# A change to a kernel

A Trainium2 kernel in Tile for eight cores. Each change is traced through the code before it is run; then its result is given, and at the end why.

## The inputs

From the reference program:

~~~python
kernel_name = 'mk_seq_preln_d1_jaxref_r8_0cb931'
~~~

The reference program's inputs, by name, type and shape, before any split over the cores:

~~~text
L0_attn_x: bfloat16 [4, 512, 128]
L0_attn_W_B: bfloat16 [128, 128]
L0_attn_b_B: bfloat16 [128]
L0_attn_W_C: bfloat16 [128, 128]
L0_attn_b_C: bfloat16 [128]
L0_attn_W_dt1: bfloat16 [128, 32]
L0_attn_b_dt1: bfloat16 [32]
L0_attn_W_dt2: bfloat16 [32, 128]
L0_attn_b_dt2: bfloat16 [128]
L0_attn_omega_base: bfloat16 [128]
L0_attn_D: bfloat16 [128]
L0_attn_W_out: bfloat16 [128, 128]
L0_attn_b_out: bfloat16 [128]
L0_ffn_Wr: bfloat16 [8, 128]
L0_ffn_W1: bfloat16 [8, 512, 128]
L0_ffn_W2: bfloat16 [8, 128, 512]
L0_ffn_W3: bfloat16 [8, 512, 128]
~~~

## The kernel

This version passes the check below.

~~~python
import math
import concourse.bass as bass
from concourse import mybir
from concourse.libnrt import PhysicalAddress, get_dma_mask_from_physical, logical_to_physical_core_id
ACT = mybir.ActivationFunctionType
ALU = mybir.AluOpType
AX = mybir.AxisListType
ET = mybir.EngineType
F32 = mybir.dt.float32
BF = mybir.dt.bfloat16
FH = mybir.dt.float16
I32 = mybir.dt.int32
GROUPS = [list(range(8))]
RANKS = ("core_a", "core_b", "hbm")
MAGIC = 12582912.0
NE = 8
CAP = 72
NS = 7 * CAP
GR = 3 * CAP // 2
def input_shard_spec():
    return {
        "L0_attn_x": (("core_a", "core_b"), None, None),
        "L0_ffn_W1": (RANKS, None, None),
        "L0_ffn_W2": (RANKS, None, None),
        "L0_ffn_W3": (RANKS, None, None),
    }
def kernel(tc, ins, outs):
    nc = tc.nc
    out = outs[0]
    P = 128
    def row(name):
        return ins[name][:].rearrange("(o n) -> o n", o=1)
    with tc.tile_pool(name="c", bufs=1) as cp, tc.tile_pool(name="w", bufs=4) as wp, \
            tc.tile_pool(name="ps", bufs=2, space=bass.MemoryType.PSUM) as pp, \
            tc.tile_pool(name="p1", bufs=1, space=bass.MemoryType.PSUM) as p1, \
            tc.manual_schedule(engines={ET.PE, ET.DVE, ET.Activation, ET.Pool, ET.SP}):
        def ps(tag, dt=F32):
            t = pp.tile([P, 512], F32, name="ps_" + tag, tag=tag)
            return t if dt == F32 else t[:].bitcast(dt)
        mm = nc.tensor.matmul
        def add(o, l, r):
            mm(o, l, r, start=False, stop=True, skip_group_check=True)
        def load(t, src):
            nc.sync.dma_start(out=t, in_=src)
        def col(name):
            return ins[name][:].rearrange("(n o) -> n o", o=1)
        xt = cp.tile([P, 2, 2, P], BF, name="xt")
        load(xt[:], ins["L0_attn_x"][0].rearrange("(c p t) d -> p c t d", c=2, p=P))
        wd1 = cp.tile([P, 32], BF, name="wd1")
        load(wd1[:], ins["L0_attn_W_dt1"][:, :])
        wz = cp.tile([P, 2, P], BF, name="wz")
        nc.vector.memset(wz[:], 0.0)
        bz = cp.tile([P, 1], BF, name="bz")
        nc.vector.memset(bz[:], 0.0)
        nc.vector.memset(bz[32:33, :], 1.0)
        load(wz[0:32, 0], ins["L0_attn_W_dt2"][:, :])
        load(bz[0:32, :], col("L0_attn_b_dt1"))
        load(wz[32:33, 0], row("L0_attn_b_dt2"))
        load(wz[32:33, 1], row("L0_attn_b_B"))
        rows = cp.tile([1, 3, P], BF, name="rows")
        load(rows[:, 0], row("L0_attn_omega_base"))
        wb = cp.tile([P, P], BF, name="wb")
        load(wb[:], ins["L0_attn_W_B"][:, :])
        w13 = cp.tile([P, 2, 4, P], BF, name="w13")
        load(w13[:, 0], ins["L0_ffn_W1"][0].rearrange("(p b) d -> p b d", p=P))
        wr = cp.tile([NE, P], BF, name="wr")
        load(wr[:], ins["L0_ffn_Wr"][:, :])
        load(w13[:, 1], ins["L0_ffn_W3"][0].rearrange("(p b) d -> p b d", p=P))
        dcol = cp.tile([P, 2], BF, name="dcol")
        load(dcol[:, 0:1], col("L0_attn_D"))
        wo = cp.tile([P, P], BF, name="wo")
        load(wo[:], ins["L0_attn_W_out"][:, :])
        wc = cp.tile([P, P], BF, name="wc")
        load(wc[:], ins["L0_attn_W_C"][:, :])
        load(rows[:, 1], row("L0_attn_b_C"))
        w2n = cp.tile([P, 512], BF, name="w2n")
        load(w2n[:], ins["L0_ffn_W2"][0])
        load(rows[:, 2], row("L0_attn_b_out"))
        load(dcol[:, 1:2], col("L0_attn_b_out"))
        scr = cp.tile([P, 2], F32, name="scr")
        hpi = cp.tile([P, 1], F32, name="hpi")
        nc.vector.memset(hpi[:], math.pi / 2)
        ncap = cp.tile([1, 1], F32, name="ncap")
        nc.vector.memset(ncap[:], -float(CAP))
        nc.scalar.preload_act_table_set("natural_log_exp_and_others")
        eps = cp.tile([P, 1], F32, name="eps")
        nc.vector.memset(eps[:], 1e-5)
        nhalf = cp.tile([P, 2], F32, name="nhalf")
        nc.vector.memset(nhalf[:], -0.5)
        zer = cp.tile([1, 512], BF, name="zer")
        nc.vector.memset(zer[:], 0.0)
        win = cp.tile([P, 2, P], FH, name="win")
        zero = cp.tile([P, 512], FH, name="zero")
        nc.vector.memset(zero[:], 0.0)
        onb = cp.tile([P, 256], BF, name="onb")
        nc.gpsimd.memset(onb[:], 1.0)
        onh = cp.tile([P, P], FH, name="onh")
        def diag(name, dt, one, n=P):
            t = cp.tile([P, P], dt, name=name)
            nc.gpsimd.affine_select(out=t[0:n, 0:n], in_=one[0:n, 0:n], pattern=[[-1, n]], base=0, channel_multiplier=1,
                                    compare_op=ALU.is_equal, fill=0.0)
            return t
        idb = diag("idb", BF, onb)
        nc.gpsimd.memset(onh[:], 1.0)
        idh = diag("idh", FH, onh)
        def ramp(j, base):
            nc.gpsimd.affine_select(out=win[:, j], in_=onh[:], pattern=[[1, P]], base=base, channel_multiplier=-1,
                                    compare_op=ALU.is_ge, fill=0.0)
        strict, tri = win[:, 0], win[:, 1]
        ramp(0, -1)
        ramp(1, 0)
        def rsqrt(v, name):
            ve = cp.tile([P, 2], F32, name=name + "e")
            nc.vector.tensor_scalar(out=ve[:], in0=v, scalar1=1e-5, scalar2=None, op0=ALU.add)
            y = cp.tile([P, 2], F32, name=name)
            nc.gpsimd.tensor_tensor(out=y[:], in0=ve[:], in1=nhalf[:], op=ALU.pow)
            return y
        idle = p1.tile([P, 512], F32, name="idle")
        def busy(n, w=128, first=False, at=None):
            for _ in range(n):
                mm((idle if at is None else at)[:, 256:256 + w], onb[:, 0:P], onb[:, 0:1].to_broadcast([P, w]), start=first, stop=True, skip_group_check=True)
        busy(1, 256, True)
        pid = nc.partition_id(engines=[ET.DVE, ET.PE])
        half = pid % 2
        def own(a, j):
            return a[:, j].rearrange("p t f -> p (t f)")[:, bass.ds(half * P, P)]
        w13T = cp.tile([P, 2, 512], BF, name="w13T")
        w2T = cp.tile([P, 512], BF, name="w2T")
        wall13 = cp.tile([P, NE, 2, 512], BF, name="wall13")
        wall2 = cp.tile([P, NE, 512], BF, name="wall2")
        def wtrans(j):
            pt = ps("t", BF) if j == 0 else p1.tile([P, 512], F32, name="wt", tag="m")[:].bitcast(BF)
            for b in range(4):
                src = w13[:, j, b] if j < 2 else w2n[:].rearrange("d (f b) -> d b f", b=4)[:, b]
                nc.tensor.transpose(pt[:, b * P:(b + 1) * P], src, idb[:])
            return pt[:, 0:512]
        busy(4, 256)
        busy(1)
        pv = ps("h", BF)
        nc.tensor.transpose(pv[0:32, 0:P], wd1[:], idb[:])
        wd1T = cp.tile([32, P], BF, name="wd1T")
        nc.scalar.copy(out=wd1T[:], in_=pv[0:32, 0:P])
        busy(2, 256)
        pw = ps("h")
        mm(pw[:, 0:P], wd1T[:], wz[0:32, 0], start=True, stop=True)
        w12 = cp.tile([P, P], FH, name="w12")
        busy(2, 256)
        mv = cp.tile([P, 4, 2], F32, name="mv")
        xn = cp.tile([P, 2, 2, P], FH, name="xn")
        xnT = cp.tile([P, 2, 2, P], FH, name="xnT")
        st = cp.tile([P, 4, 6], F32, name="st")
        rstd = []
        for c in range(2):
            for k in (2 * c, 2 * c + 1):
                nc.vector.bn_stats(out=st[:, k], in_=xt[:, c, k % 2])
            for k in (2 * c, 2 * c + 1):
                nc.vector.bn_aggr(out=mv[:, k], in_=st[:, k])
            lv = cp.tile([P, 2], F32, name=f"lv{c}")
            nc.scalar.activation(out=lv[:], in_=mv[:, 2 * c:2 * c + 2, 1], func=ACT.Ln, bias=eps[:])
            rstd.append(cp.tile([P, 2], F32, name=f"r{c}"))
            nc.scalar.activation(out=rstd[c][:], in_=lv[:], func=ACT.Exp, scale=-0.5)
        nc.scalar.preload_act_table(ACT.Softplus)
        cc_ = tc.collective(replica_groups=GROUPS, shared_outs=[wall13[:], wall2[:]], sems=3)
        cc = cc_.__enter__()
        sw = cc.sems
        iot = cp.tile([P, NS], FH, name="iot")
        nc.gpsimd.iota(iot[:], pattern=[[1, NS]], base=1, channel_multiplier=0, allow_small_or_imprecise_dtypes=True)
        sid = cp.tile([P, 5], F32, name="sid")
        nc.gpsimd.iota(sid[:, 0:1], pattern=[[0, 1]], base=1, channel_multiplier=1, allow_small_or_imprecise_dtypes=True)
        nc.gpsimd.iota(sid[:, 1:5], pattern=[[GR, 4]], base=CAP + 1, channel_multiplier=1, allow_small_or_imprecise_dtypes=True)
        brow = cp.tile([1, 7], FH, name="brow")
        nc.gpsimd.iota(brow[:], pattern=[[-CAP, 7]], base=6 * CAP + 1, channel_multiplier=0, allow_small_or_imprecise_dtypes=True)
        zbs = []
        def normal(c):
            for t in range(2):
                k = 2 * c + t
                nc.vector.tensor_scalar(out=xn[:, c, t], in0=xt[:, c, t], scalar1=mv[:, k, 0:1], scalar2=rstd[c][:, t:t + 1],
                                        op0=ALU.subtract, op1=ALU.mult)
                nc.tensor.transpose(pts[c][:, t * P:(t + 1) * P], xn[:, c, t], idh[:])
        def flip(c):
            nc.vector.tensor_copy(out=xnT[:, c].rearrange("p t f -> p (t f)"), in_=pts[c][:, 0:256])
        def bias(c):
            zbs.append(ps("z"))
            mm(zbs[c][:].rearrange("p (k t s) -> p k t s", k=2, t=2), bz[:].to_broadcast([P, P]),
               wz[:].unsqueeze(2).to_broadcast([P, 2, 2, P]), start=True, stop=True)
        pts = [ps("t", FH), ps("t", FH)]
        bias(0)
        normal(0)
        nc.vector.tensor_copy(out=w12[:], in_=pw[:, 0:P])
        pom = ps("h")
        mm(pom[:, 0:P], onb[0:1, 0:P], rows[:, 0], start=True, stop=True)
        normal(1)
        flip(0)
        omc = cp.tile([P, P], FH, name="omc")
        nc.vector.tensor_scalar(out=omc[:], in0=pom[:, 0:P], scalar1=1.0 / (2 * math.pi), scalar2=None, op0=ALU.mult)
        flip(1)
        wst = cp.tile([NE, 6], F32, name="wst")
        wmv = cp.tile([NE, 2], F32, name="wmv")
        wrc = cp.tile([NE, P], FH, name="wrc")
        cs = cp.tile([P, 2, 2, 2, P], FH, name="cs")
        prd = cp.tile([P, 2, 2, 2, P], FH, name="prd")
        dw = cp.tile([P, 2, 2, P], FH, name="dw")
        con = cp.tile([P, 2, 2, P], FH, name="con")
        dt = cp.tile([P, 2, 2, P], FH, name="dt")
        kk = cp.tile([P, 2, 256], F32, name="kk")
        rr = cp.tile([P, 2, 2, P], F32, name="rr")
        ra = cp.tile([P, 2, 2, P], F32, name="ra")
        def content(c, t):
            nc.vector.tensor_tensor(out=con[:, c, t], in0=zbs[c][:, 256 + t * P:256 + (t + 1) * P], in1=xn[:, c, t], op=ALU.mult)
        for c in range(2):
            if c:
                bias(1)
            zb = zbs[c]
            for t in range(2):
                add(zb[:, t * P:(t + 1) * P], xnT[:, c, t], w12[:])
            for t in range(2):
                add(zb[:, (2 + t) * P:(3 + t) * P], xnT[:, c, t], wb[:])
            nc.scalar.activation(out=dt[:, c].rearrange("p t s -> p (t s)"), in_=zb[:, 0:256], func=ACT.Softplus)
        pt1 = wtrans(0)
        pt3 = wtrans(1)
        nc.scalar.activation(out=scr[:, 1:2], in_=dt[:, 1, 0, 0:1], func=ACT.Silu)
        diagD = cp.tile([P, P], BF, name="diagD")
        nc.gpsimd.tensor_tensor(out=diagD[:], in0=idb[:], in1=dcol[:, 0:1].to_broadcast([P, P]), op=ALU.mult)
        xnTf = xnT[:].rearrange("p c t f -> p (c t f)")
        xtf = xt[:].rearrange("p c t f -> p (c t f)")
        phs = []
        def phase(c):
            ph = ps("h")
            phs.append(ph)
            phv = ph[:, 0:256].rearrange("p (t s) -> p t s", t=2)
            if c:
                for t in range(2):
                    mm(phv, onh[:], dw[:, 0, t].unsqueeze(1).to_broadcast([P, 2, P]), start=t == 0, stop=True, skip_group_check=True)
            mm(phv, tri, dw[:, c, 0].unsqueeze(1).to_broadcast([P, 2, P]), start=c == 0, stop=True, skip_group_check=True)
            add(ph[:, 0:P], strict, dw[:, c, 1])
            add(ph[:, P:256], tri, dw[:, c, 1])
        def rnd(c):
            nc.vector.tensor_scalar(out=kk[:, c], in0=phs[c][:, 0:256], scalar1=MAGIC, scalar2=MAGIC, op0=ALU.add, op1=ALU.subtract)
        def rem(c):
            nc.vector.tensor_tensor(out=rr[:, c].rearrange("p t s -> p (t s)"), in0=phs[c][:, 0:256], in1=kk[:, c], op=ALU.subtract)
        def mag(c):
            nc.vector.tensor_scalar(out=ra[:, c].bitcast(I32), in0=rr[:, c].bitcast(I32), scalar1=0x7FFFFFFF, scalar2=None, op0=ALU.bitwise_and)
        for c in range(2):
            nc.vector.tensor_tensor(out=dw[:, c], in0=dt[:, c], in1=omc[:].unsqueeze(1).to_broadcast([P, 2, P]), op=ALU.mult)
            phase(c)
            if c == 0:
                nc.vector.tensor_copy(out=w13T[:, 0], in_=pt1)
        pp1 = ps("t", BF)
        nc.tensor.transpose(pp1[:, 0:P], wo[:], idb[:])
        for j in range(2):
            nc.tensor.transpose(pp1[:, (j + 1) * P:(j + 2) * P], own(xt, j), idb[:])
        pcT = ps("t")
        mm(pcT[:, 0:256], rows[:, 1], onb[0:1, 0:256], start=True, stop=True)
        for j in range(2):
            add(pcT[:, j * P:(j + 1) * P], wc[:], own(xnT, j))
        pys = [idle]
        def py_prep(j):
            pv = pys[j][:, 0:P]
            mm(pys[j][:], onh[:], zero[:], start=True, stop=True)
            add(pv, onb[0:1, 0:P], rows[:, 2])
            add(pv, idb[:], own(xt, j))
            add(pv, own(xnT, j), diagD[:])
        py_prep(0)
        rnd(0)
        hold = cp.tile([P, 1], F32, name="hold")
        nc.gpsimd.tensor_copy(out=hold[:], in_=dw[:, 1, 0, 0:1])
        inc = [cc.remote_dma_broadcast_einops(wall13[:, :, 0], w13T[:, 0], remote_sem=sw[0], repeat="R p f -> S p R f")]
        nc.vector.bn_stats(out=wst[:], in_=wr[:])
        rem(0)
        nc.vector.bn_aggr(out=wmv[:], in_=wst[:])
        nc.gpsimd.tensor_scalar(out=wrc[:], in0=wr[:], scalar1=wmv[:, 0:1], scalar2=None, op0=ALU.subtract)
        rnd(1)
        mag(0)
        rem(1)
        content(0, 0)
        mag(1)
        content(0, 1)
        for c in range(2):
            nc.scalar.activation(out=cs[:, c, :, 1], in_=rr[:, c], func=ACT.Sin, scale=6.283185)
            if c == 0:
                CT = cp.tile([P, 256], F32, name="CT")
                nc.scalar.copy(out=CT[:], in_=pcT[:, 0:256])
            nc.scalar.activation(out=cs[:, c, :, 0], in_=ra[:, c], func=ACT.Sin, scale=-6.283185, bias=hpi[:])
        nc.scalar.copy(out=w13T[:, 1], in_=pt3)
        inc.append(cc.remote_dma_broadcast_einops(wall13[:, :, 1], w13T[:, 1], remote_sem=sw[1], repeat="R p f -> S p R f"))
        pmem = [ps("z"), ps("z")]
        pp2 = ps("h", FH)
        pys.append(ps("h"))
        nc.tensor.transpose(pp2[:, 0:NE], wrc[:], idh[0:NE, 0:NE])
        wrT = cp.tile([P, 3, NE], FH, name="wrT")
        nc.scalar.copy(out=wrT[:, 0], in_=pp2[:, 0:NE])
        wxT = cp.tile([P, 3, P], BF, name="wxT")
        nc.scalar.copy(out=wxT[:].rearrange("p k f -> p (k f)"), in_=pp1[:, 0:384])
        py_prep(1)
        busy(1, 256, True, pmem[0])
        busy(3, 256, at=pmem[0])
        wsel = win[:].rearrange("p b m -> p (b m)")[:, bass.ds(half * P, P)]
        def products(c):
            for t in range(2):
                nc.vector.tensor_tensor(out=prd[:, c, t], in0=cs[:, c, t], in1=con[:, c, t].unsqueeze(1).to_broadcast([P, 2, P]), op=ALU.mult)
        def gain(j, w, c, t):
            mm(pmem[j][:, 0:256], w, prd[:, c, t].rearrange("p k s -> p (k s)"), start=(c, t) == (0, 0), stop=(c, t) == (j, 1))
        products(0)
        for t in range(2):
            content(1, t)
        gain(0, tri, 0, 0)
        gain(0, wsel, 0, 1)
        gain(1, onh[:], 0, 0)
        gain(1, onh[:], 0, 1)
        products(1)
        gain(1, tri, 1, 0)
        gain(1, wsel, 1, 1)
        u = cp.tile([P, 2, 2, P], BF, name="u")
        retT = cp.tile([P, 2, P], BF, name="retT")
        prT = []
        def weigh(j):
            nc.vector.tensor_tensor(out=u[:, j].rearrange("p k s -> p (k s)"), in0=pmem[j][:, 0:256],
                                    in1=cs[:, j].rearrange("p t k s -> p (t k s)")[:, bass.ds(half * 256, 256)], op=ALU.mult)
        def turn(j):
            prT.append(ps("t"))
            mm(prT[j][:, 0:P], u[:, j, 0], idb[:], start=True, stop=False)
            mm(prT[j][:, 0:P], u[:, j, 1], idb[:], start=False, stop=True)
        weigh(0)
        nc.vector.tensor_tensor(out=wrT[:, 1], in0=wrT[:, 0], in1=dcol[:, 0:1].to_broadcast([P, NE]), op=ALU.mult)
        weigh(1)
        turn(0)
        pp3 = ps("h")
        mm(pp3[:, 0:NE], wxT[:, 0], wrT[:, 0], start=True, stop=True)
        nc.scalar.copy(out=wrT[:, 2], in_=pp3[:, 0:NE])
        pl = ps("z")
        mm(pl[:, 0:16].rearrange("p (t e) -> p t e", t=2), dcol[:, 1:2].to_broadcast([P, P]), wrT[:, 0].unsqueeze(1).to_broadcast([P, 2, NE]), start=True, stop=True)
        for j in range(2):
            add(pl[:, j * NE:(j + 1) * NE], wxT[:, 1 + j], wrT[:, 0])
            add(pl[:, j * NE:(j + 1) * NE], own(xnT, j), wrT[:, 1])
        turn(1)
        pt4 = wtrans(2)
        nc.scalar.copy(out=w2T[:], in_=pt4)
        inc.append(cc.remote_dma_broadcast_einops(wall2[:], w2T[:], remote_sem=sw[2], repeat="R p f -> S p R f"))
        for k in range(2):
            cc.wait_inc(sw[k], inc[k], acquire=[wall13[:, :, k]])
        cc.wait_inc(sw[2], inc[2], acquire=[wall2[:]])
        cc_.__exit__(None, None, None)
        acc = p1.tile([P, 512], F32, name="acc", tag="m")
        acc0, accr = idle[:, 256:512], acc[:, 0:256]
        dum = ps("z")
        busy(1, 256, True, dum)
        st2 = cp.tile([P, 2, 6], F32, name="st2")
        mv2 = cp.tile([P, 2, 2], F32, name="mv2")
        for j in range(2):
            nc.vector.tensor_tensor(out=retT[:, j], in0=prT[j][:, 0:P], in1=CT[:, j * P:(j + 1) * P], op=ALU.mult)
            add(pl[:, j * NE:(j + 1) * NE], retT[:, j], wrT[:, 2])
            add(pys[j][:, 0:P], retT[:, j], wo[:])
        mm(accr, onh[:], zero[:, 0:256], start=True, stop=True)
        busy(3, 256, at=dum)
        plv = pl[:, 0:16].rearrange("p (t e) -> p t e", t=2)
        nc.vector.bn_stats(out=st2[:, 0], in_=pys[0][:, 0:P])
        mo = cp.tile([P, 2], F32, name="mo")
        nc.vector.tensor_reduce(out=mo[:], in_=plv[:, :, 1:NE], op=ALU.max, axis=AX.X)
        nc.vector.bn_stats(out=st2[:, 1], in_=pys[1][:, 0:P])
        msk = cp.tile([P, 2, 7], FH, name="msk")
        nc.vector.tensor_tensor(out=msk[:], in0=plv[:, :, 1:NE], in1=mo[:].unsqueeze(2).to_broadcast([P, 2, 7]), op=ALU.is_equal)
        pk = ps("h")
        pkv = pk[:, 0:14].rearrange("p (t e) -> p t e", t=2)
        mm(pkv, onh[0:1, :], brow[:].unsqueeze(1).to_broadcast([1, 2, 7]), start=True, stop=True)
        for (a, t, s) in ((strict, 0, 0), (onh[:], 1, 0), (strict, 1, 1)):
            add(pkv[:, t], a, msk[:, s])
        pn = ps("t")
        for t in range(2):
            mm(pn[0:1, 0:7], onh[:, 0:1], msk[:, t], start=t == 0, stop=t == 1)
        over = cp.tile([1, 7], F32, name="over")
        flg = cp.tile([1, 1], F32, name="flg")
        nc.scalar.activation(out=over[:], in_=pn[0:1, 0:7], func=ACT.Relu, bias=ncap[:], accum_out=flg[:])
        for j in range(2):
            nc.vector.bn_aggr(out=mv2[:, j], in_=st2[:, j])
        yr = rsqrt(mv2[:, :, 1], "r2")
        sp = cp.tile([P, 2, 7], F32, name="sp")
        nc.vector.tensor_tensor(out=sp[:], in0=pkv, in1=msk[:], op=ALU.mult)
        ma = cp.tile([P, 2], F32, name="ma")
        nc.vector.tensor_tensor(out=ma[:], in0=plv[:, :, 0], in1=mo[:], op=ALU.max)
        pos = cp.tile([P, 2], F32, name="pos")
        nc.vector.tensor_reduce(out=pos[:], in_=sp[:], op=ALU.max, axis=AX.X)
        xn2 = cp.tile([P, 2, P], FH, name="xn2")
        xn2T = cp.tile([P, 256], FH, name="xn2T")
        pm = cp.tile([P, 2, NS], FH, name="pm")
        def onehot(t):
            nc.vector.tensor_scalar(out=pm[:, t], in0=iot[:], scalar1=pos[:, t:t + 1], scalar2=None, op0=ALU.is_equal)
        onehot(0)
        pt = ps("t", FH)
        px = ps("t")
        busy(4, 256, at=dum)
        spill = nc.values_load(flg[:].bitcast(I32), engines=[ET.PE, ET.Activation, ET.Pool])
        busy(1, 256, at=dum)
        nb = cp.tile([P, 1], F32, name="nb")
        nc.vector.scalar_tensor_tensor(out=nb[:], in0=mv2[:, 1, 0:1], scalar=-1.0, in1=yr[:, 1:2], op0=ALU.mult, op1=ALU.mult)
        nc.vector.tensor_scalar(out=xn2[:, 0], in0=pys[0][:, 0:P], scalar1=mv2[:, 0, 0:1], scalar2=yr[:, 0:1], op0=ALU.subtract, op1=ALU.mult)
        nc.scalar.activation(out=xn2[:, 1], in_=pys[1][:, 0:P], func=ACT.Identity, scale=yr[:, 1:2], bias=nb[:])
        def every_token():
            nc.gpsimd.memset(sid[:], -1.0)
            pa, p3 = ps("z"), ps("h")
            pt2 = p3[:].bitcast(FH)
            for t in range(2):
                nc.tensor.transpose(pt2[:, t * P:(t + 1) * P], xn2[:, t], idh[:])
            xe = cp.tile([P, 256], FH, name="xe")
            nc.scalar.copy(out=xe[:], in_=pt2[:, 0:256])
            left = cp.tile([P, 2], F32, name="left")
            nc.gpsimd.memset(left[:], 1.0)
            for e in range(1, 8):
                me = wp.tile([P, 2], F32, name="me")
                nc.gpsimd.tensor_tensor(out=me[:], in0=left[:], in1=msk[:, :, e - 1], op=ALU.mult)
                nc.gpsimd.tensor_tensor(out=left[:], in0=left[:], in1=me[:], op=ALU.subtract)
                hs = []
                for qq in range(2):
                    for pz, m in ((pa, 0), (p3, 1)):
                        for j in range(2):
                            b = (2 * qq + j) * P
                            mm(pz[:, j * 256:(j + 1) * 256], wall13[:, e, m, b:b + P], xe[:], start=True, stop=True)
                    da = wp.tile([P, 512], BF, name="da")
                    nc.scalar.activation(out=da[:], in_=pa[:], func=ACT.Silu)
                    db = wp.tile([P, 512], F32, name="db")
                    nc.scalar.copy(out=db[:], in_=p3[:])
                    dh = wp.tile([P, 512], BF, name="dh")
                    nc.gpsimd.tensor_tensor(out=dh[:], in0=da[:], in1=db[:], op=ALU.mult)
                    hs.append(dh)
                for t in range(2):
                    for b in range(4):
                        mm(pa[:, 0:P], hs[b // 2][:, (b % 2) * 256 + t * P:(b % 2) * 256 + (t + 1) * P], wall2[:, e, b * P:(b + 1) * P],
                           start=b == 0, stop=b == 3)
                    do = wp.tile([P, P], BF, name="do")
                    nc.scalar.activation(out=do[:], in_=pa[:, 0:P], func=ACT.Identity, scale=me[:, t:t + 1])
                    add(accr[:, t * P:(t + 1) * P], idb[:], do[:])
        with tc.If(spill != 0):
            every_token()
        onehot(1)
        dp = cp.tile([P, 2, P], FH, name="dp")
        for t in range(2):
            nc.vector.tensor_scalar(out=dp[:, t], in0=idh[:], scalar1=pos[:, t:t + 1], scalar2=None, op0=ALU.mult)
        for t in range(2):
            nc.tensor.transpose(pt[:, t * P:(t + 1) * P], xn2[:, t], idh[:])
        nc.scalar.copy(out=xn2T[:], in_=pt[:, 0:256])
        x1 = cp.tile([P, 2, P], F32, name="x1")
        nc.scalar.copy(out=x1[:, 1], in_=pys[1][:, 0:P])
        for t in range(2):
            mm(px[:, 0:NS], xn2[:, t], pm[:, t], start=t == 0, stop=t == 1)
        lsh = cp.tile([P, 2, NE], F32, name="lsh")
        nc.vector.tensor_tensor(out=lsh[:], in0=plv, in1=ma[:].unsqueeze(2).to_broadcast([P, 2, NE]), op=ALU.subtract)
        lsc = cp.tile([P, 2, NE], F32, name="lsc")
        nc.vector.tensor_tensor(out=lsc[:], in0=lsh[:], in1=yr[:].unsqueeze(2).to_broadcast([P, 2, NE]), op=ALU.mult)
        th = cp.tile([P, 2, NE], F32, name="th")
        xs = cp.tile([P, 7, CAP], FH, name="xs")
        xsf = xs[:].rearrange("p e c -> p (e c)")
        pmT = cp.tile([P, 5, 256], FH, name="pmT")
        F4 = 4 * CAP
        hq = {}
        sls = {}
        def into(it, m):
            pz = ps("h" if m else "z")
            if it[0] == "s":
                for j in range(2):
                    b = (2 * it[1] + j) * P
                    mm(pz[:, j * 256:(j + 1) * 256], wall13[:, 0, m, b:b + P], xn2T[:], start=True, stop=True)
                return pz[:]
            for b in range(4):
                mm(pz[:, b * CAP:(b + 1) * CAP], wall13[:, it[1], m, b * P:(b + 1) * P], xs[:, 7 - it[1]], start=True, stop=True)
            return pz[:, 0:F4]
        def gate(it):
            pa = into(it, 0)
            sl_ = wp.tile([P, 512], BF, name="sl_")
            sls[it] = sl_[:, 0:pa.shape[1]]
            nc.scalar.activation(out=sls[it], in_=pa, func=ACT.Silu)
        def value(it):
            p3 = into(it, 1)
            hh = wp.tile([P, 512], BF, name="hh")
            nc.vector.tensor_tensor(out=hh[:, 0:p3.shape[1]], in0=p3, in1=sls[it], op=ALU.mult)
            hq["0%d" % it[1] if it[0] == "s" else it[1]] = hh
        def down0(qq):
            hh = hq["0%d" % qq]
            for j in range(2):
                b = (2 * qq + j) * P
                for t in range(2):
                    add(acc0[:, t * P:(t + 1) * P], hh[:, j * 256 + t * P: j * 256 + (t + 1) * P], wall2[:, 0, b:b + P])
        pog, otg, ocg = [], [], []
        def down(e):
            hh = hq[e]
            if e in (1, 4):
                pog.append(ps("t"))
            c = 2 * CAP - (e - 1) % 3 * CAP
            for b in range(4):
                mm(pog[-1][:, c:c + CAP], wall2[:, e, b * P:(b + 1) * P], hh[:, b * CAP:(b + 1) * CAP], start=b == 0, stop=b == 3)
        def gather():
            otg.append(cp.tile([P, 2 * GR], BF, name=f"ot{len(otg)}"))
            nc.scalar.copy(out=otg[-1][:], in_=pog[-1][:, 0:2 * GR])
        def turnb():
            tb = ps("t", BF)
            for k in range(2):
                nc.tensor.transpose(tb[0:GR, k * P:(k + 1) * P], otg[-1][:, k * GR:(k + 1) * GR], idb[:])
            ocg.append(cp.tile([P, 2 * P], BF, name=f"oc{len(ocg)}"))
            nc.scalar.copy(out=ocg[-1][0:GR, :], in_=tb[0:GR, 0:256])
        def back(g):
            for k in range(2):
                for t in range(2):
                    add(accr[:, t * P:(t + 1) * P], pmT[0:GR, 3 - 2 * g + k, t * P:(t + 1) * P], ocg[g][0:GR, k * P:(k + 1) * P])
        def last():
            hh = hq[7]
            po = ps("t")
            for b in range(4):
                mm(po[0:CAP, 0:P], hh[:, b * CAP:(b + 1) * CAP], wall2[:, 7, b * P:(b + 1) * P], start=b == 0, stop=b == 3)
            ob = cp.tile([P, P], BF, name="ob")
            nc.scalar.copy(out=ob[0:CAP, :], in_=po[0:CAP, 0:P])
            return ob
        def slots(k, eng=nc.vector):
            eng.tensor_scalar(out=pmT[:, k], in0=pbs[:], scalar1=sid[:, k:k + 1], scalar2=None, op0=ALU.is_equal)
        pb = ps("t")
        for t in range(2):
            mm(pb[:, t * P:(t + 1) * P], onh[:], dp[:, t], start=True, stop=True)
        pbs = cp.tile([P, 256], FH, name="pbs")
        nc.vector.tensor_copy(out=pbs[:], in_=pb[:, 0:256])
        H = 4 * CAP
        nc.scalar.copy(out=xsf[:, NS - H:NS], in_=px[:, NS - H:NS])
        for k in (3, 4, 1, 2):
            slots(k, nc.gpsimd)
        every = cp.tile([P, 4, 2, 2, P], BF, name="every")
        cf_ = tc.collective(replica_groups=GROUPS, shared_outs=[every[:]], sems=3)
        cf = cf_.__enter__()
        recv = cf.sems
        tp = cp.tile([P, 2, NE], F32, name="tp")
        tm = cp.tile([P, 2, NE], F32, name="tm")
        tr = cp.tile([P, 2, NE], F32, name="tr")
        ex = cp.tile([P, 2, NE], F32, name="ex")
        es, em, den, den2, rden, g0, g1 = (cp.tile([P, 2], F32, name=n) for n in ("es", "em", "den", "den2", "rden", "g0", "g1"))
        v = nc.vector
        gates = [
            lambda: (v.tensor_scalar(out=tp[:], in0=th[:], scalar1=1.0, scalar2=None, op0=ALU.add),
                     v.tensor_scalar(out=tm[:], in0=th[:], scalar1=-1.0, scalar2=1.0, op0=ALU.mult, op1=ALU.add)),
            lambda: v.reciprocal(out=tr[:], in_=tm[:]),
            lambda: v.tensor_tensor(out=ex[:], in0=tp[:], in1=tr[:], op=ALU.mult),
            lambda: (v.tensor_reduce(out=es[:], in_=ex[:], op=ALU.add, axis=AX.X),
                     v.tensor_reduce(out=em[:], in_=ex[:, :, 1:NE], op=ALU.max, axis=AX.X)),
            lambda: v.tensor_tensor(out=den[:], in0=em[:], in1=ex[:, :, 0], op=ALU.add),
            lambda: v.scalar_tensor_tensor(out=den2[:], in0=es[:], scalar=1e-9, in1=den[:], op0=ALU.mult, op1=ALU.max),
            lambda: v.reciprocal(out=rden[:], in_=den2[:]),
            lambda: (v.tensor_tensor(out=g0[:], in0=ex[:, :, 0], in1=rden[:], op=ALU.mult),
                     v.tensor_tensor(out=g1[:], in0=em[:], in1=rden[:], op=ALU.mult)),
        ]
        y = cp.tile([P, 2, P], F32, name="y")
        items = [("s", 0), ("r", 1), ("r", 2), ("r", 3), ("r", 4), ("r", 5), ("r", 6), ("s", 1), ("r", 7)]
        gate(items[0])
        value(items[0])
        nc.scalar.activation(out=th[:], in_=lsc[:], func=ACT.Tanh, scale=0.5)
        nc.scalar.copy(out=x1[:, 0], in_=pys[0][:, 0:P])
        gate(items[1])
        value(items[1])
        gates.pop(0)()
        gate(items[2])
        nc.scalar.copy(out=xsf[:, 0:NS - H], in_=px[:, 0:NS - H])
        for k in range(2, 9):
            if k < 8:
                gate(items[k + 1])
            value(items[k])
            for _ in range(2 if k > 3 else 1):
                if gates:
                    gates.pop(0)()
            f, a = items[k - 2]
            (down0 if f == "s" else down)(a)
            if (f, a) in (("r", 3), ("r", 6)):
                gather()
            if (f, a) == ("r", 4):
                turnb()
            if (f, a) == ("r", 5):
                back(0)
        slots(0)
        down0(1)
        turnb()
        ob = last()
        back(1)
        for t in range(2):
            nc.vector.scalar_tensor_tensor(out=y[:, t], in0=acc0[:, t * P:(t + 1) * P], scalar=g0[:, t:t + 1], in1=x1[:, t], op0=ALU.mult, op1=ALU.add)
        for t in range(2):
            add(accr[:, t * P:(t + 1) * P], pmT[0:CAP, 0, t * P:(t + 1) * P], ob[0:CAP, :])
        yo = every[:, 0, :, 0]
        for t in range(2):
            nc.vector.scalar_tensor_tensor(out=yo[:, t], in0=accr[:, t * P:(t + 1) * P], scalar=g1[:, t:t + 1], in1=y[:, t], op0=ALU.mult, op1=ALU.add)
        outv = out[:, :, :].rearrange("b (c p t) d -> p b c (t d)", c=2, p=P)
        def place(arm, r):
            return PhysicalAddress.from_phys(logical_to_physical_core_id(arm.logical - arm.logical % 8 + r, arm.node_id_4), node_id=arm.node_id_4)
        def mask(a, b):
            return get_dma_mask_from_physical(a.phys, b.phys)
        for arm in tc.SwitchCoreId([ET.Pool, ET.SP]):
            dst = place(arm, 0)
            r = arm.logical % 8
            if r:
                for j in range(2):
                    cf.remote_dma(every[:, r // 2, j, r % 2], yo[:, j], remote_sem=recv[r.bit_length() - 1], pid=dst.pnc, routing_id=dst.rid,
                                  dma_engine_mask=mask(arm.pa, dst))
            else:
                cf.wait_entry_barrier(synchronizes=[])
                for k, (lo, hi) in enumerate(((0, 1), (1, 2), (2, 4))):
                    part = every[:, lo:hi]
                    cf.wait_inc(recv[k], sum(2 * mask(place(arm, q), dst).bit_count() for q in range(2 * lo, 2 * hi) if q), acquire=[part])
                    nc.sync.dma_start(out=outv[:, lo:hi], in_=part.rearrange("p b c t d -> p b c (t d)"))
        cf_.__exit__(None, None, None)
~~~

## The check

Each version is built for the chip and then run in the instruction-level simulator with its race detector on. The run must end, and the outputs must be finite and agree with the reference within bounds. A version can fail by a data race, a semaphore race, a deadlock, NaN or inf, wrong values, a read of memory that it has not written, or a refusal by the build. The simulator fills memory that was never written with NaN and refuses most reads of bytes that still belong to an earlier tile. Tile gives a tile its slot at its first write; tiles of one tag take their slots in the order in which the code first writes them, while other ready work may be reordered; a deadlock over slots is found when the kernel is built.

## Change 1, to the kernel above

~~~diff
--- before.py
+++ after.py
@@ -385,7 +385,6 @@
         def onehot(t):
             nc.vector.tensor_scalar(out=pm[:, t], in0=iot[:], scalar1=pos[:, t:t + 1], scalar2=None, op0=ALU.is_equal)
         onehot(0)
-        pt = ps("t", FH)
         px = ps("t")
         busy(4, 256, at=dum)
         spill = nc.values_load(flg[:].bitcast(I32), engines=[ET.PE, ET.Activation, ET.Pool])
@@ -434,20 +433,21 @@
         dp = cp.tile([P, 2, P], FH, name="dp")
         for t in range(2):
             nc.vector.tensor_scalar(out=dp[:, t], in0=idh[:], scalar1=pos[:, t:t + 1], scalar2=None, op0=ALU.mult)
-        for t in range(2):
-            nc.tensor.transpose(pt[:, t * P:(t + 1) * P], xn2[:, t], idh[:])
-        nc.scalar.copy(out=xn2T[:], in_=pt[:, 0:256])
         x1 = cp.tile([P, 2, P], F32, name="x1")
+        H = 4 * CAP
+        xs = cp.tile([P, 7, CAP], FH, name="xs")
+        xsf = xs[:].rearrange("p e c -> p (e c)")
+        def gathered(lo, hi):
+            for t in range(2):
+                mm(px[:, lo:hi], xn2[:, t], pm[:, t, lo:hi], start=t == 0, stop=t == 1)
+        gathered(NS - H, NS)
+        nc.scalar.copy(out=xsf[:, NS - H:NS], in_=px[:, NS - H:NS])
         nc.scalar.copy(out=x1[:, 1], in_=pys[1][:, 0:P])
-        for t in range(2):
-            mm(px[:, 0:NS], xn2[:, t], pm[:, t], start=t == 0, stop=t == 1)
         lsh = cp.tile([P, 2, NE], F32, name="lsh")
         nc.vector.tensor_tensor(out=lsh[:], in0=plv, in1=ma[:].unsqueeze(2).to_broadcast([P, 2, NE]), op=ALU.subtract)
         lsc = cp.tile([P, 2, NE], F32, name="lsc")
         nc.vector.tensor_tensor(out=lsc[:], in0=lsh[:], in1=yr[:].unsqueeze(2).to_broadcast([P, 2, NE]), op=ALU.mult)
         th = cp.tile([P, 2, NE], F32, name="th")
-        xs = cp.tile([P, 7, CAP], FH, name="xs")
-        xsf = xs[:].rearrange("p e c -> p (e c)")
         pmT = cp.tile([P, 5, 256], FH, name="pmT")
         F4 = 4 * CAP
         hq = {}
@@ -470,7 +470,10 @@
         def value(it):
             p3 = into(it, 1)
             hh = wp.tile([P, 512], BF, name="hh")
-            nc.vector.tensor_tensor(out=hh[:, 0:p3.shape[1]], in0=p3, in1=sls[it], op=ALU.mult)
+            n = p3.shape[1]
+            w = n if it != ("s", 1) else 256
+            for lo in range(0, n, w):
+                nc.vector.tensor_tensor(out=hh[:, lo:lo + w], in0=p3[:, lo:lo + w], in1=sls[it][:, lo:lo + w], op=ALU.mult)
             hq["0%d" % it[1] if it[0] == "s" else it[1]] = hh
         def down0(qq):
             hh = hq["0%d" % qq]
@@ -514,71 +517,75 @@
             mm(pb[:, t * P:(t + 1) * P], onh[:], dp[:, t], start=True, stop=True)
         pbs = cp.tile([P, 256], FH, name="pbs")
         nc.vector.tensor_copy(out=pbs[:], in_=pb[:, 0:256])
-        H = 4 * CAP
-        nc.scalar.copy(out=xsf[:, NS - H:NS], in_=px[:, NS - H:NS])
-        for k in (3, 4, 1, 2):
+        for k in (3, 4):
             slots(k, nc.gpsimd)
         every = cp.tile([P, 4, 2, 2, P], BF, name="every")
-        cf_ = tc.collective(replica_groups=GROUPS, shared_outs=[every[:]], sems=3)
-        cf = cf_.__enter__()
-        recv = cf.sems
         tp = cp.tile([P, 2, NE], F32, name="tp")
         tm = cp.tile([P, 2, NE], F32, name="tm")
-        tr = cp.tile([P, 2, NE], F32, name="tr")
         ex = cp.tile([P, 2, NE], F32, name="ex")
-        es, em, den, den2, rden, g0, g1 = (cp.tile([P, 2], F32, name=n) for n in ("es", "em", "den", "den2", "rden", "g0", "g1"))
-        v = nc.vector
-        gates = [
-            lambda: (v.tensor_scalar(out=tp[:], in0=th[:], scalar1=1.0, scalar2=None, op0=ALU.add),
-                     v.tensor_scalar(out=tm[:], in0=th[:], scalar1=-1.0, scalar2=1.0, op0=ALU.mult, op1=ALU.add)),
-            lambda: v.reciprocal(out=tr[:], in_=tm[:]),
-            lambda: v.tensor_tensor(out=ex[:], in0=tp[:], in1=tr[:], op=ALU.mult),
-            lambda: (v.tensor_reduce(out=es[:], in_=ex[:], op=ALU.add, axis=AX.X),
-                     v.tensor_reduce(out=em[:], in_=ex[:, :, 1:NE], op=ALU.max, axis=AX.X)),
-            lambda: v.tensor_tensor(out=den[:], in0=em[:], in1=ex[:, :, 0], op=ALU.add),
-            lambda: v.scalar_tensor_tensor(out=den2[:], in0=es[:], scalar=1e-9, in1=den[:], op0=ALU.mult, op1=ALU.max),
-            lambda: v.reciprocal(out=rden[:], in_=den2[:]),
-            lambda: (v.tensor_tensor(out=g0[:], in0=ex[:, :, 0], in1=rden[:], op=ALU.mult),
-                     v.tensor_tensor(out=g1[:], in0=em[:], in1=rden[:], op=ALU.mult)),
-        ]
+        es, em, den, den2, g0, g1 = (cp.tile([P, 2], F32, name=n) for n in ("es", "em", "den", "den2", "g0", "g1"))
+        v, g = nc.vector, nc.gpsimd
+        def gates():
+            g.tensor_scalar(out=tp[:], in0=th[:], scalar1=1.0, scalar2=None, op0=ALU.add)
+            g.tensor_scalar(out=tm[:], in0=th[:], scalar1=-1.0, scalar2=1.0, op0=ALU.mult, op1=ALU.add)
+            g.tensor_tensor(out=ex[:], in0=tp[:], in1=tm[:], op=ALU.divide)
+        def gates2():
+            v.tensor_reduce(out=es[:], in_=ex[:], op=ALU.add, axis=AX.X)
+            v.tensor_reduce(out=em[:], in_=ex[:, :, 1:NE], op=ALU.max, axis=AX.X)
+            g.tensor_tensor(out=den[:], in0=em[:], in1=ex[:, :, 0], op=ALU.add)
+            g.tensor_scalar(out=es[:], in0=es[:], scalar1=1e-9, scalar2=None, op0=ALU.mult)
+            g.tensor_tensor(out=den2[:], in0=es[:], in1=den[:], op=ALU.max)
+            g.tensor_tensor(out=g0[:], in0=ex[:, :, 0], in1=den2[:], op=ALU.divide)
+            g.tensor_tensor(out=g1[:], in0=em[:], in1=den2[:], op=ALU.divide)
         y = cp.tile([P, 2, P], F32, name="y")
-        items = [("s", 0), ("r", 1), ("r", 2), ("r", 3), ("r", 4), ("r", 5), ("r", 6), ("s", 1), ("r", 7)]
+        items = [("r", e) for e in range(1, 8)] + [("s", 0), ("s", 1)]
         gate(items[0])
         value(items[0])
+        gathered(0, NS - H)
         nc.scalar.activation(out=th[:], in_=lsc[:], func=ACT.Tanh, scale=0.5)
-        nc.scalar.copy(out=x1[:, 0], in_=pys[0][:, 0:P])
+        gates()
         gate(items[1])
         value(items[1])
-        gates.pop(0)()
+        nc.scalar.copy(out=xsf[:, 0:NS - H], in_=px[:, 0:NS - H])
         gate(items[2])
-        nc.scalar.copy(out=xsf[:, 0:NS - H], in_=px[:, 0:NS - H])
+        nc.scalar.copy(out=x1[:, 0], in_=pys[0][:, 0:P])
+        pt = ps("t", FH)
+        for t in range(2):
+            nc.tensor.transpose(pt[:, t * P:(t + 1) * P], xn2[:, t], idh[:])
         for k in range(2, 9):
             if k < 8:
                 gate(items[k + 1])
+            if k == 2:
+                nc.scalar.copy(out=xn2T[:], in_=pt[:, 0:256])
             value(items[k])
-            for _ in range(2 if k > 3 else 1):
-                if gates:
-                    gates.pop(0)()
-            f, a = items[k - 2]
-            (down0 if f == "s" else down)(a)
-            if (f, a) in (("r", 3), ("r", 6)):
+            if k == 3:
+                gates2()
+                cf_ = tc.collective(replica_groups=GROUPS, shared_outs=[every[:]], sems=3)
+                cf = cf_.__enter__()
+                recv = cf.sems
+            if k in (4, 5, 6):
+                slots((1, 2, 0)[k - 4])
+            e = items[k - 2][1]
+            if e < 7:
+                down(e)
+            if e in (3, 6):
                 gather()
-            if (f, a) == ("r", 4):
+            if e == 4:
                 turnb()
-            if (f, a) == ("r", 5):
+            if e == 5:
                 back(0)
-        slots(0)
+        ob = last()
+        turnb()
+        down0(0)
+        back(1)
+        for t in range(2):
+            add(accr[:, t * P:(t + 1) * P], pmT[0:CAP, 0, t * P:(t + 1) * P], ob[0:CAP, :])
+        for t in range(2):
+            nc.vector.scalar_tensor_tensor(out=y[:, t], in0=accr[:, t * P:(t + 1) * P], scalar=g1[:, t:t + 1], in1=x1[:, t], op0=ALU.mult, op1=ALU.add)
         down0(1)
-        turnb()
-        ob = last()
-        back(1)
-        for t in range(2):
-            nc.vector.scalar_tensor_tensor(out=y[:, t], in0=acc0[:, t * P:(t + 1) * P], scalar=g0[:, t:t + 1], in1=x1[:, t], op0=ALU.mult, op1=ALU.add)
-        for t in range(2):
-            add(accr[:, t * P:(t + 1) * P], pmT[0:CAP, 0, t * P:(t + 1) * P], ob[0:CAP, :])
         yo = every[:, 0, :, 0]
         for t in range(2):
-            nc.vector.scalar_tensor_tensor(out=yo[:, t], in0=accr[:, t * P:(t + 1) * P], scalar=g1[:, t:t + 1], in1=y[:, t], op0=ALU.mult, op1=ALU.add)
+            nc.vector.scalar_tensor_tensor(out=yo[:, t], in0=acc0[:, t * P:(t + 1) * P], scalar=g0[:, t:t + 1], in1=y[:, t], op0=ALU.mult, op1=ALU.add)
         outv = out[:, :, :].rearrange("b (c p t) d -> p b c (t d)", c=2, p=P)
         def place(arm, r):
             return PhysicalAddress.from_phys(logical_to_physical_core_id(arm.logical - arm.logical % 8 + r, arm.node_id_4), node_id=arm.node_id_4)
~~~

### Trace

1. The diff, hunk by hunk.
 - Hunk 1 removes the early `pt = ps("t", FH)`, leaving `px` declared there (tag t, two banks).
 - Hunk 2 moves `H` and `xs` up. It splits the gather matmul into `gathered(lo, hi)`, runs the upper columns and copies them at once, and removes the early `pt` transposes.
 - Hunk 3 splits the multiply in `value` into 256-column halves for `("s", 1)`.
 - Hunk 4 leaves only `slots(3)` and `slots(4)` on Pool and moves the `cf` entry into the loop. It rewrites the gates with Pool divides, puts the shared expert last in `items`, moves the low gather and the `pt` transposes, and reorders the tail.

2. Names. `H`, `xs` and `xsf` are defined before `gathered` is called. `tr`, `rden` and the popped `gates` list are gone, and no remaining line reads them. `g = nc.gpsimd` does not collide with `back(g)`, whose g is a parameter. `recv` and `cf` are set at k=3 and first used in the `SwitchCoreId` arms. Every use has its definition.

3. Column split of the gather. NS = 504 and H = 288, so the upper part is 216:504 and the low part 0:216. `xs[:, 7 - e]` takes index 6 for expert 1 and 3 for expert 4, whose columns start at 216. The upper part therefore serves experts 1 to 4, the low part experts 5 to 7. The low copy is issued after `value(items[1])`. Expert 5 is `items[4]`, gated at k=3. Does any gate read low columns early? `gate(items[3])` at k=2 is expert 4, index 3, in the upper part. None does.

4. Written-bits in `px`. `gathered(NS - H, NS)` runs t=0 with start and t=1 with stop, then `nc.scalar.copy(out=xsf[:, NS - H:NS]...` reads it. `gathered(0, NS - H)` later starts a second group in that bank. The PSUM page of the Trainium skill states that `first_mm` clears the bits of the whole 2 KiB bank but not the data. Could that lose the first group? It has already finished both matmuls and never accumulates again, and its columns were copied out earlier. The second group's t=1 finds bits set only by its own t=0 in 0:216, and adds there. Sums are right. The PE write against the ACT read of the same bank is an overlap within one tile, and the framework orders it by bank.

5. Tag t slots, in first-write order: prT0, prT1, pn, px, pb, pt, pog0, pog1, tb, po, tb. Call the slots A and B.
 - pn gets A. px gets B after prT1 is read by `retT`. pb gets A after `over` has read pn.
 - pt gets A, free after the `pbs` copy; px's B is freed by the low copy. On ACT that copy stands ahead of `gate(items[2])`'s Silu. It needs `gathered(0, NS - H)`, ahead of the transposes on PE. There is no backward wait.
 - pog0 is first written at k=2 by `down(1)` and takes B, free after the low copy. pt is freed by the `xn2T` copy, also at k=2.
 - At k=4 expert 3 comes down and `gather()` frees pog0. At k=5 `down(4)` writes pog1, with both slots free, and `turnb` takes the other slot, released by the `ocg` copy. At k=7 `gather()` frees pog1.
 - After the loop `last()` takes one slot and `turnb()` the other.
 No cycle appears.

6. Loop trips. `items` is experts 1 to 7, then s0, s1. At k=2 items[3] is gated, items[2] valued and expert 1 brought down. At k=5 items[6] is gated, items[5] valued and expert 4 brought down. At k=8 nothing is gated, s1 is valued, and e=7 skips `down`. `last()` then reads `hq[7]`, set at k=6. `down0(0)` reads `"00"` from k=7 and `down0(1)` reads `"01"` from k=8. The four `hh` slots hold at most products k-2 to k in the loop, and experts 7, s0 and s1 at the end. s0 is first gated at k=6, after `xn2T` was filled at k=2.

7. Tags z and h. `pl` is last read by `lsh`, issued before `gate(items[0])`. `dum` is finished before that. On h, `pk` was read by `sp`, and `pys[1]` by the `x1[:, 1]` copy before the first `value`. Both tags turn over forwards.

8. The `value` split. For s1, n=512 and w=256, giving lo = 0 and 256. For experts n=w=288, one trip. Each piece has one PSUM and one SBUF input on VectorE, within that engine's limit. The halves match the offsets `j * 256` in `down0`.

9. `pmT`. back(0) at k=6 reads planes 3 and 4, written on Pool before the loop. back(1), after the loop, reads planes 1 and 2, written at k=4 and 5. The final add reads plane 0, written at k=6. Plane 3's base is 73 + 216 = 289 = 4·72 + 1, expert 3's first slot, matching pog0's column 0. All planes are written first.

10. Gates on Pool. Operands `tp`, `tm`, `ex`, `es`, `den`, `den2`, `g0` and `g1` are SBUF fp32, so the ban on PSUM for GpSimd is kept. Is `ALU.divide` accepted there? The Trainium skill does not say; `rsqrt` already runs `ALU.pow` on Pool. Nothing printed shows a refusal, and this remains the least certain operand. Values: `lsc` is at most 0, so `th` lies in [-1, 0] and `tm` in [1, 2]; no zero divisor. `ex[:, :, 0]` and `em` include the maximum, whose ex is 1, so `den2` is at least about 1. DVE writes `es` and `em`, then Pool rewrites `es`: tile dependencies order them. Each Pool core reads only its own partitions.

11. Tail. Formerly acc0·g0 + x1, then accr·g1. Now accr·g1 + x1 into `y`, then acc0·g0 + y into `yo`: the same sum. `accr` holds back(0), back(1) and the `ob` adds before the first DVE read. `acc0` was zeroed by `py_prep(0)` across idle's 512 columns, and the `x1[:, 0]` copy of idle is issued before any `down0`. PE may run `down0(1)` while DVE reads `accr`, but idle and acc are different banks.

12. Collective entry. `every` has its own slot, and its first local write, `yo`, still falls between entry and exit. The remote sends, core 0's `wait_entry_barrier` and its counted waits are unchanged. The Pool work ahead of entry depends on DVE reductions of local data only, so no core waits on a peer to reach entry.

13. Weighing. The riskiest access is the second start in `px`'s bank after the upper part was gathered. It closes on the upper copy being issued before `gathered(0, NS - H)`, and on the clear touching bits only. The residual doubt is whether the build accepts divide on Pool. The forecast is a pass.

Verdict before the run: it passes the check (chance of passing: 87 in 100).

### Result

The version was refused by the build.

~~~text
AssertionError: tensor_tensor on nc.gpsimd: divide with in0 dt.float32, in1 dt.float32 and out dt.float32 has no Pool-engine datapath: with a floating-point out the Pool engine runs only pow, or add, subtract and mult on floating-point inputs (neuron-cc: NCC_IBIR766 "the Pool engine only supports pow/add/subtract/mult for float TensorTensor", or NCC_IXCG966 / NCC_IXCG083 when in0 is a 32- or 64-bit integer); use nc.vector.tensor_tensor
~~~

## Trying a fix

The message refuses tensor_tensor on nc.gpsimd with divide, where in0, in1 and out are float32: with a floating-point out, Pool runs only pow, add, subtract and mult. The change set this off with `g.tensor_tensor(out=ex[:], in0=tp[:], in1=tm[:], op=ALU.divide)` in `gates`. Step 10 left divide open and argued from pow, which is on the permitted list. The two divides by `den2` in `gates2` have the same fault, and so has the Pool tensor_tensor with `ALU.max` that forms `den2`. A repair has to supply the quotients and the maximum without those forms. VectorE's reciprocal and its scalar_tensor_tensor with mult and max already served in the passing kernel; the products by the reciprocals are mult and can stay on Pool. The moved gates and the new item order remain.

~~~diff
--- before.py
+++ after.py
@@ -523,19 +523,21 @@
         tp = cp.tile([P, 2, NE], F32, name="tp")
         tm = cp.tile([P, 2, NE], F32, name="tm")
+        tr = cp.tile([P, 2, NE], F32, name="tr")
         ex = cp.tile([P, 2, NE], F32, name="ex")
-        es, em, den, den2, g0, g1 = (cp.tile([P, 2], F32, name=n) for n in ("es", "em", "den", "den2", "g0", "g1"))
+        es, em, den, den2, rden, g0, g1 = (cp.tile([P, 2], F32, name=n) for n in ("es", "em", "den", "den2", "rden", "g0", "g1"))
         v, g = nc.vector, nc.gpsimd
         def gates():
             g.tensor_scalar(out=tp[:], in0=th[:], scalar1=1.0, scalar2=None, op0=ALU.add)
             g.tensor_scalar(out=tm[:], in0=th[:], scalar1=-1.0, scalar2=1.0, op0=ALU.mult, op1=ALU.add)
-            g.tensor_tensor(out=ex[:], in0=tp[:], in1=tm[:], op=ALU.divide)
+            v.reciprocal(out=tr[:], in_=tm[:])
+            g.tensor_tensor(out=ex[:], in0=tp[:], in1=tr[:], op=ALU.mult)
         def gates2():
             v.tensor_reduce(out=es[:], in_=ex[:], op=ALU.add, axis=AX.X)
             v.tensor_reduce(out=em[:], in_=ex[:, :, 1:NE], op=ALU.max, axis=AX.X)
             g.tensor_tensor(out=den[:], in0=em[:], in1=ex[:, :, 0], op=ALU.add)
-            g.tensor_scalar(out=es[:], in0=es[:], scalar1=1e-9, scalar2=None, op0=ALU.mult)
-            g.tensor_tensor(out=den2[:], in0=es[:], in1=den[:], op=ALU.max)
-            g.tensor_tensor(out=g0[:], in0=ex[:, :, 0], in1=den2[:], op=ALU.divide)
-            g.tensor_tensor(out=g1[:], in0=em[:], in1=den2[:], op=ALU.divide)
+            v.scalar_tensor_tensor(out=den2[:], in0=es[:], scalar=1e-9, in1=den[:], op0=ALU.mult, op1=ALU.max)
+            v.reciprocal(out=rden[:], in_=den2[:])
+            g.tensor_tensor(out=g0[:], in0=ex[:, :, 0], in1=rden[:], op=ALU.mult)
+            g.tensor_tensor(out=g1[:], in0=em[:], in1=rden[:], op=ALU.mult)
         y = cp.tile([P, 2, P], F32, name="y")
         items = [("r", e) for e in range(1, 8)] + [("s", 0), ("s", 1)]
~~~

Every remaining floating-point tensor_tensor that the gates put on Pool is an add or a mult, so this refusal cannot recur there. `tr` and `rden` add 72 bytes per partition before padding. The new crossings between VectorE and Pool run forwards: `tm` needs only `th`, and `den2` needs only `den` and `es`. The build stopped before the new slot order and the split gather were tried, so a fault hidden there is the main remaining risk; the forecast is a pass. Chance of passing: 87 in 100.

The patched version passed the check.

The run confirms that the build accepts the gates without a Pool divide or max, and that the split gather, new slot order and tail pass together; no part was tested alone, and the patched version was not run on a chip. The patch cures the fault. It gives up the divides, the maximum and the 1e-9 scale on Pool, which keeps the products and now waits for VectorE's reciprocals. The entry stays at k=3.

## Why change 1 failed

What an engine may run depends on the op together with its dtypes, and here the rule comes from the build's message. Before the change VectorE ran all of the arithmetic in the `gates` list, with quotients formed as a reciprocal and a mult, so Pool's list did not apply to these lines. The message names no tile; `gates()` is called before `gates2()`, so the divide into `ex` is likely the call that it refused.

On a chip. The build refuses this version, so no program exists and nothing reaches a chip.

The trace in hindsight. Step 10 reached the place and closed it wrongly. It asked "Is `ALU.divide` accepted there?" and answered that "`rsqrt` already runs `ALU.pow` on Pool. Nothing printed shows a refusal". One accepted op says nothing of another; step 13 then called this only a residual doubt. Step 10 also passed over `op=ALU.max` on Pool.

The printed code held a warning. The passing kernel's Pool `tensor_tensor` calls use only pow, mult and subtract, and it made quotients with `v.reciprocal` and a mult. The exact list appears only in the message.

Step 13 also named the second start in `px` as the riskiest access, above a new pairing of op and engine. The patched version keeps that second start and passes.

Step 12 goes too far with "no core waits on a peer to reach entry". The data of `gates2()` is local, but in the code's order its VectorE reductions stand behind `value` calls, whose matmuls read `wall13`, which the peers fill. This is harmless, since every core issues its weight sends before it needs a peer's weights.

Step 5 holds: both slots are free for `down(4)` at k=5, since the `xn2T` copy at k=2 frees pt and the `gather()` copy at k=4 frees pog0, both issued earlier. The run of the patched version bears out that there is no cycle.

To carry over. When elementwise work moves to Pool, check each `tensor_tensor` op together with its dtypes: with a floating-point out the message allows only pow, or add, subtract and mult on floating-point inputs. Divide and max must be looked for separately, since a neighbouring accepted op proves nothing.
